# Moving most of the final layer norm's reciprocal square roots from the Pool engine to Newton steps on the Vector engine

A Trainium2 kernel in raw Bass, reviewed for correctness before it was run.

## The reference

~~~python
import numpy as np
import jax
import jax.numpy as jnp
def _softmax(x, axis=-1):
    return jax.nn.softmax(x, axis=axis)
def _gelu(x):
    return jax.nn.gelu(x, approximate=True)
def _silu(x):
    return jax.nn.silu(x)
def _sigmoid(x):
    return jax.nn.sigmoid(x)
def _layernorm(x, axis=-1, eps=1e-05):
    m = jnp.mean(x, axis=axis, keepdims=True)
    v = jnp.var(x, axis=axis, keepdims=True)
    return (x - m) / jnp.sqrt(v + eps)
def _scatter_add(tgt, idx, src, axis=0):
    return tgt.at[idx].add(src)
def _segment_sum(src, seg, n):
    return jax.ops.segment_sum(src, seg, n)
kernel_name = 'mk_seq_postln_d1_jaxref_r8_6560d0'
def setup_inputs(seed: int=0):
    np.random.seed(seed)
    _w = jnp.asarray
    def _L0_attn_setup():
        import jax, jax.numpy as jnp
        import numpy as np
        D_MODEL = 128
        D_STATE = 128
        D_CONV = 4
        EXPAND = 2
        HEADDIM = 64
        D_INNER = EXPAND * D_MODEL
        NHEADS = D_INNER // HEADDIM
        CONV_DIM = D_INNER + 2 * D_STATE
        D_IN_PROJ = 2 * D_INNER + 2 * D_STATE + NHEADS
        EPS = 1e-05
        B, L = (2, 512)
        key = jax.random.key(seed)
        ks = jax.random.split(key, 8)
        return {'x': jax.random.normal(ks[0], (B, L, D_MODEL), dtype=jnp.float32), 'in_proj_w': jax.random.normal(ks[1], (D_MODEL, D_IN_PROJ), dtype=jnp.float32) * 0.02, 'conv_w': jax.random.normal(ks[2], (D_CONV, CONV_DIM), dtype=jnp.float32) * 0.2, 'conv_b': jnp.zeros((CONV_DIM,), dtype=jnp.float32), 'norm_w': jnp.ones((D_INNER,), dtype=jnp.float32), 'out_proj_w': jax.random.normal(ks[3], (D_INNER, D_MODEL), dtype=jnp.float32) * 0.02, 'dt_bias': jax.random.normal(ks[4], (NHEADS,), dtype=jnp.float32) * 0.1, 'A_log': jax.random.normal(ks[5], (NHEADS,), dtype=jnp.float32) * 0.1, 'D': jnp.ones((NHEADS,), dtype=jnp.float32)}
    _L0_attn_in = _L0_attn_setup()
    def _L0_ffn_setup():
        import jax, jax.numpy as jnp
        import numpy as np
        D_MODEL = 128
        HIDDEN = 256
        E_ROUTED = 14
        E_SHARED = 2
        TOP_K = 2
        EPS = 1e-09
        RMS_EPS = 1.1920929e-07
        def _ffn(xn, rw, W1, W2):
            ms = jnp.mean(xn * xn, axis=-1, keepdims=True)
            h = xn * jax.lax.rsqrt(ms + RMS_EPS) * rw
            return jax.nn.silu(h @ W1) @ W2
        key = jax.random.key(seed)
        ks = jax.random.split(key, 9)
        B, T = (2, 128)
        x = jax.random.normal(ks[0], (B, T, D_MODEL), dtype=jnp.float32)
        router_w = jax.random.normal(ks[1], (D_MODEL, E_ROUTED), dtype=jnp.float32) * 0.006
        rms_w = jnp.ones((E_ROUTED, D_MODEL), dtype=jnp.float32)
        w1 = jax.random.normal(ks[2], (E_ROUTED, D_MODEL, HIDDEN), dtype=jnp.float32) * 0.02
        w2 = jax.random.normal(ks[3], (E_ROUTED, HIDDEN, D_MODEL), dtype=jnp.float32) * 0.02
        rms_w_s = jnp.ones((E_SHARED, D_MODEL), dtype=jnp.float32)
        w1_s = jax.random.normal(ks[4], (E_SHARED, D_MODEL, HIDDEN), dtype=jnp.float32) * 0.02
        w2_s = jax.random.normal(ks[5], (E_SHARED, HIDDEN, D_MODEL), dtype=jnp.float32) * 0.02
        return {'x': x, 'router_w': router_w, 'rms_w': rms_w, 'w1': w1, 'w2': w2, 'rms_w_s': rms_w_s, 'w1_s': w1_s, 'w2_s': w2_s}
    _L0_ffn_in = _L0_ffn_setup()
    _d = {'L0_attn_x': _L0_attn_in['x'], 'L0_attn_in_proj_w': _L0_attn_in['in_proj_w'], 'L0_attn_conv_w': _L0_attn_in['conv_w'], 'L0_attn_conv_b': _L0_attn_in['conv_b'], 'L0_attn_norm_w': _L0_attn_in['norm_w'], 'L0_attn_out_proj_w': _L0_attn_in['out_proj_w'], 'L0_attn_dt_bias': _L0_attn_in['dt_bias'], 'L0_attn_A_log': _L0_attn_in['A_log'], 'L0_attn_D': _L0_attn_in['D'], 'L0_ffn_router_w': _L0_ffn_in['router_w'], 'L0_ffn_rms_w': _L0_ffn_in['rms_w'], 'L0_ffn_w1': _L0_ffn_in['w1'], 'L0_ffn_w2': _L0_ffn_in['w2'], 'L0_ffn_rms_w_s': _L0_ffn_in['rms_w_s'], 'L0_ffn_w1_s': _L0_ffn_in['w1_s'], 'L0_ffn_w2_s': _L0_ffn_in['w2_s']}
    _x0 = _d['L0_attn_x']
    _d['L0_attn_x'] = jax.random.normal(jax.random.fold_in(jax.random.key(seed), 1), (8, 1024, 128), dtype=_x0.dtype)
    del _x0
    return _d
def reference(L0_attn_x, L0_attn_in_proj_w, L0_attn_conv_w, L0_attn_conv_b, L0_attn_norm_w, L0_attn_out_proj_w, L0_attn_dt_bias, L0_attn_A_log, L0_attn_D, L0_ffn_router_w, L0_ffn_rms_w, L0_ffn_w1, L0_ffn_w2, L0_ffn_rms_w_s, L0_ffn_w1_s, L0_ffn_w2_s):
    def _L0_attn_ref(x, in_proj_w, conv_w, conv_b, norm_w, out_proj_w, dt_bias, A_log, D):
        import jax, jax.numpy as jnp
        import numpy as np
        D_MODEL = 128
        D_STATE = 128
        D_CONV = 4
        EXPAND = 2
        HEADDIM = 64
        D_INNER = EXPAND * D_MODEL
        NHEADS = D_INNER // HEADDIM
        CONV_DIM = D_INNER + 2 * D_STATE
        D_IN_PROJ = 2 * D_INNER + 2 * D_STATE + NHEADS
        EPS = 1e-05
        B, L = (2, 512)
        Bb, Ll, _ = x.shape
        zxbcdt = jnp.einsum('bld,df->blf', x, in_proj_w)
        z, xBC, dt = jnp.split(zxbcdt, [D_INNER, D_INNER + CONV_DIM], axis=-1)
        xp = jnp.pad(xBC, ((0, 0), (D_CONV - 1, 0), (0, 0)))
        y_conv = conv_b
        for k in range(D_CONV):
            y_conv = y_conv + xp[:, k:k + Ll, :] * conv_w[D_CONV - 1 - k]
        xBC = jax.nn.silu(y_conv)
        x_part, B_part, C_part = jnp.split(xBC, [D_INNER, D_INNER + D_STATE], axis=-1)
        x_heads = x_part.reshape(Bb, Ll, NHEADS, HEADDIM)
        dt = jax.nn.softplus(dt + dt_bias)
        A = -jnp.exp(A_log)
        state0 = jnp.zeros((Bb, NHEADS, HEADDIM, D_STATE), dtype=x.dtype)
        def scan_fn(state, inp):
            dt_t, x_t, B_t, C_t = inp
            decay = jnp.exp(A[None, :] * dt_t)
            state = state * decay[:, :, None, None]
            state = state + (x_t * dt_t[:, :, None])[..., None] * B_t[:, None, None, :]
            y_t = jnp.einsum('bhpn,bn->bhp', state, C_t)
            return (state, y_t)
        _, y_acc = jax.lax.scan(scan_fn, state0, (dt.transpose(1, 0, 2), x_heads.transpose(1, 0, 2, 3), B_part.transpose(1, 0, 2), C_part.transpose(1, 0, 2)))
        y = y_acc.transpose(1, 0, 2, 3).reshape(Bb, Ll, D_INNER)
        y = y + x_part * jnp.repeat(D, HEADDIM)[None, None, :]
        g = y * jax.nn.silu(z)
        g = g * jax.lax.rsqrt(jnp.mean(g ** 2, axis=-1, keepdims=True) + EPS) * norm_w
        return jnp.einsum('bld,df->blf', g, out_proj_w)
    def _L0_ffn_ref(x, router_w, rms_w, w1, w2, rms_w_s, w1_s, w2_s):
        import jax, jax.numpy as jnp
        import numpy as np
        D_MODEL = 128
        HIDDEN = 256
        E_ROUTED = 14
        E_SHARED = 2
        TOP_K = 2
        EPS = 1e-09
        RMS_EPS = 1.1920929e-07
        def _ffn(xn, rw, W1, W2):
            ms = jnp.mean(xn * xn, axis=-1, keepdims=True)
            h = xn * jax.lax.rsqrt(ms + RMS_EPS) * rw
            return jax.nn.silu(h @ W1) @ W2
        B, T, D = x.shape
        N = B * T
        xf = x.reshape(N, D)
        gates = jax.nn.softmax(xf @ router_w, axis=-1)
        top_v, top_i = jax.lax.top_k(gates, TOP_K)
        masked = jnp.zeros_like(gates).at[jnp.arange(N)[:, None], top_i].set(top_v)
        masked = masked / (masked.sum(axis=-1, keepdims=True) + EPS)
        routed = jax.vmap(lambda rw_, W1_, W2_: _ffn(xf, rw_, W1_, W2_))(rms_w, w1, w2)
        routed_out = jnp.einsum('end,ne->nd', routed, masked)
        shared = jax.vmap(lambda rw_, W1_, W2_: _ffn(xf, rw_, W1_, W2_))(rms_w_s, w1_s, w2_s).sum(0)
        return (routed_out + shared).reshape(B, T, D)
    x = L0_attn_x
    x = _layernorm(x + _L0_attn_ref(x, L0_attn_in_proj_w, L0_attn_conv_w, L0_attn_conv_b, L0_attn_norm_w, L0_attn_out_proj_w, L0_attn_dt_bias, L0_attn_A_log, L0_attn_D), axis=-1)
    x = _layernorm(x + _L0_ffn_ref(x, L0_ffn_router_w, L0_ffn_rms_w, L0_ffn_w1, L0_ffn_w2, L0_ffn_rms_w_s, L0_ffn_w1_s, L0_ffn_w2_s), axis=-1)
    return x
_drawn_inputs = setup_inputs
def setup_inputs(seed=0):
    import zlib
    import numpy as np
    out = dict(_drawn_inputs(seed))
    spreads = {'L0_attn_conv_b': (0.0, 0.1),
     'L0_attn_norm_w': (1.0, 0.2),
     'L0_attn_D': (1.0, 0.595),
     'L0_ffn_rms_w': (1.0, 0.6),
     'L0_ffn_rms_w_s': (1.0, 0.6)}
    factors = {'L0_attn_dt_bias': 64.0, 'L0_attn_A_log': 200.0}
    for name, (base, spread) in spreads.items():
        noise = np.random.default_rng([zlib.crc32(name.encode()), seed]).standard_normal(out[name].shape)
        drawn = base * np.exp(spread * noise) if base else spread * noise
        out[name] = jnp.asarray(drawn.astype(out[name].dtype))
    for name, factor in factors.items():
        out[name] = (out[name] * factor).astype(out[name].dtype)
    return out
~~~

## The kernel before

This version passed the check below.

Parts that the change does not touch are left out, as marked.

~~~python
from contextlib import ExitStack
import concourse.bass as bass
from concourse import mybir
F32 = mybir.dt.float32
F32R = mybir.dt.float32r
BF16 = mybir.dt.bfloat16
I32 = mybir.dt.int32
U32 = mybir.dt.uint32
ET = mybir.EngineType
ALU = mybir.AluOpType
ACT = mybir.ActivationFunctionType
AX = mybir.AxisListType
P = 128
BANK = 512
TAPS = 4
TOP_K = 2
LN_EPS = 1e-5
RMS_EPS = 1.1920929e-07
GATE_EPS = 1e-9
A_FLOOR = -200.0
LOG1P_TERMS = 8
AHEAD = 5
HALO_AT = 2
LAG = 16
COMPUTE_SEMAPHORES = (
    "consts", "halo", "state_kept", "xend", "g_rs", "rstd", "row_targets",
    "consts_cast", "w_out_scaled", "rate_negated", "dt_raw_added", "dt_step", "conv", "running", "state",
    "mix", "y_carried", "y_sum", "skip_diag", "gated", "residual", "ln_stats", "shift",
    "logits", "top", "hot", "rows_taken", "shared_added", "w1_scaled", "early_total", "early_table", "table", "slots_turned", "w1_picked",
    "routed_out", "gate", "routed_added",
    "rate", "dt_exp", "chunk_decays", "step_decay", "rows_copied", "xbc_raw", "xbc_silu", "z_silu", "xdt", "g_squares", "bt",
    "gT_copied", "x1", "x2", "xn", "xnT_copied", "hidden_silu", "routed_silu", "gate_exp", "second_scaled",
    "dt_raw", "chunk_sums", "rows_turned", "xbc", "z", "token_major", "gram", "state_add", "y_out", "gT",
    "out_proj", "xnT", "router_out", "rank", "hidden", "down", "slotsT", "routed_hidden", "routed_down",
)
class Once:
    def __init__(self, engine, semaphores):
        self.engine, self.semaphores, self.had = engine, semaphores, {}
    def wait_ge(self, name, value):
        if value > self.had.get(name, 0):
            self.had[name] = value
            self.engine.wait_ge(self.semaphores[name], value)
class BankOrder:
    def __init__(self, banks, uses):
        self.banks, self.uses = banks, uses
        self.place = {use: n for n, use in enumerate(uses)}
    def bank(self, *use):
        return self.banks[self.place[use] % len(self.banks)]
    def before(self, *use):
        n = self.place[use] - len(self.banks)
        return self.uses[n] if n >= 0 else None
def mamba_moe(nc, xT_d, x_d, w_in_d, conv_w_d, conv_b_d, norm_w_d, w_out_d, dt_bias_d, a_log_d,
              d_skip_d, router_d, rms_w_d, w1_d, w2_d, out_d):
    D = xT_d.shape[0]
    TOK = xT_d.shape[1]
    NB = 8
    NC = TOK // P
    CPB = NC // NB
    NT = NC // 4
    TPB = NT // NB
    NH = dt_bias_d.shape[1]
    DI = norm_w_d.shape[1] * P
    HD = DI // NH
    NBLK = conv_b_d.shape[1]
    NE = w1_d.shape[1] // (2 * P)
    NR = router_d.shape[1]
    HB = 2
    NSH = (NE - NR) * HB
    W = 4 * P
    W_IN = w_in_d.shape[1]
    REGION = TOK + P
    SLOT_TILES = (TOP_K * TOK + NR * (P - 1)) // P
    GROUPS = -(-SLOT_TILES // 4)
    NOWHERE = TOP_K * TOK
    ROW = D + 1
    FIRST, LAST = -AHEAD, NC + LAG + 4
    STEPS = ((0, CPB), (CPB, 2 * CPB), (2 * CPB, NC))
    DT_CHAIN = 18
    TURNS = (STEPS[0], STEPS[1], (2 * CPB, 5 * CPB), (5 * CPB, NC))
    GATE_STEPS = 13
    EARLY_EXPERTS, EARLY_ROWS, EARLY_STEPS = 20, 23, 25
    TABLE_EXPERTS, TABLE_ROWS = 27, 34
    NA, NM = 8, 12
    EARLY = (TOP_K * NA * 4 * P - NR * (P - 1)) // P // 8 * 8
    EARLY_GROUPS = EARLY // 4
    LAST_A, LAST_M = (((TOP_K * n * 4 * P + NR * (P - 1)) // P - 1) // 4 for n in (NA, NM))
    ROUTED_AT = [NC + 2, *range(NC + 3, NC + 13, 2), *range(NC + 13, LAST)]
    FILL_AT = EARLY_GROUPS - 2
    TAIL_FROM = LAST_A + 5
    TAIL_BESIDE = min(NM, GROUPS - TAIL_FROM)
    assert TAIL_FROM + NA >= LAST_M + 5
    DT_PARTS = {-3: (STEPS[1], (NC - 8, NC)), **{i - 1: ((c0, c0 + 8),) for i, c0 in enumerate(reversed(range(STEPS[2][0], NC - 8, 8)))}}
    STEPS_FROM = {-2: 1, max(DT_PARTS) + 1: 2}
    DECAYS_AT = {-2: 0, max(DT_PARTS): 1, 11: 2}
    dispatched = nc.dram_tensor("dispatched", [(NR + 1) * REGION, D + 1], F32, kind="Internal").ap()
    decay_rows = nc.dram_tensor("decay_rows", [NC * NH, P], F32, kind="Internal").ap()
    returned = nc.dram_tensor("returned", [TOP_K * TOK, D], F32, kind="Internal").ap()
    def at(i, lo, n):
        return 0 <= i - lo < n
    def due(i, n):
        t = (i - n) // 4
        return t if (i - n) % 4 == 0 and 0 <= t < NT else None
    def steps_range(c):
        return 0 if c < STEPS[0][1] else 1 if c < STEPS[1][1] else 2
    def kept_upto(c):
        return c + 1 - (c // CPB + 1)
    def shared_units(i):
        return [i - LAG] if 0 <= i - LAG < NC + 4 else []
    def conv_unit(i, ahead):
        u = i + ahead
        return u if 0 <= u < NT * NBLK else None
    def slot_tiles(gr):
        return range(4 * gr, min(4 * gr + 4, SLOT_TILES))
    def pairs_of(gr):
        return range(2 * gr, (slot_tiles(gr)[-1] // 2) + 1)
    def tiles_upto(gr, ring):
        return 4 * (gr // ring) + len(slot_tiles(gr))
    def routed_step(i):
        return ROUTED_AT.index(i) if i in ROUTED_AT else None
    GROUPS_IN_LOOP = len(ROUTED_AT) - 2
    def tail_step(gr):
        return gr - TAIL_FROM if 0 <= gr - TAIL_FROM < TAIL_BESIDE else None
    TAIL_SETS = [(t, t + 2) for t in range(0, NT - 2, 2)] + [(NT - 2, NT - 1), (NT - 1, NT)]
    def turns_of(group):
        return [n for n, (c0, c1) in enumerate(TURNS) if STEPS[group][0] <= c0 < STEPS[group][1]]
    act_uses, dve_uses = [], []
    for i in range(FIRST, LAST):
        if i in DECAYS_AT:
            act_uses += [("turn", n) for n in turns_of(DECAYS_AT[i])]
            act_uses += [("sums", 3 * DECAYS_AT[i] + n) for n in range(3)]
        if at(i, 1, NC):
            act_uses.append(("z", i - 1))
        if at(i, 0, NC):
            act_uses.append(("xb", i))
        if conv_unit(i, AHEAD) is not None:
            act_uses.append(("xbc", conv_unit(i, AHEAD)))
        if at(i, 4, NC):
            act_uses.append(("gT", i - 4))
        act_uses += [("hidden", u) for u in shared_units(i) if u < NC]
        if due(i, 12) is not None:
            act_uses.append(("xnT", due(i, 12)))
        if due(i, 13) is not None:
            dve_uses.append(("router", due(i, 13)))
        if due(i, 15) is not None:
            dve_uses.append(("rank", due(i, 15)))
# ... lines 146 to 162 left out
    with ExitStack() as ctx:
        def sb(name, shape, dt=F32):
            return ctx.enter_context(nc.sbuf_tensor(name, shape, dt))
# ... lines 166 to 250 left out
        NHID = 2 * NSH - 1
        hid = [sb(f"hid{i}", [P, W]) for i in range(NHID)]
        dt_raw, dt_s, dt_p, dt_q = (hid[i][:, 0:NC * NH].rearrange("p (c h) -> p c h", h=NH) for i in range(4))
        banks = [ctx.enter_context(nc.psum_tensor(f"bank{i}", [P, BANK], F32)) for i in range(8)]
        act_ring, dve_ring = BankOrder(banks[0:3], act_uses), BankOrder(banks[3:6], dve_uses)
        proj_bank, down_bank = banks[6], banks[7]
        def carver(area):
            at = [0]
            def carve(n):
                at[0] += n
                return area[:, at[0] - n:at[0]]
            return carve, at
        slots_in = [sb(f"slots_in{i}", [P, 4, ROW]) for i in range(7)]
        carve, used = carver(xT[:])
        slots_out = [carve(W) for _ in range(3)]
        slotsT = [carve(W) for _ in range(3)]
        w1_now = [carve(HB * P) for _ in range(8)]
        gexp = carve(NC * NR).rearrange("p (c r) -> p c r", c=NC)
        AREA_UNITS = 4 * -(-used[0] // W)
        carve, _ = carver(raw[:].rearrange("p k i -> p (k i)"))
        hidden_r = [carve(W) for _ in range(4)]
        carve, _ = carver(xT[:, 12 * W:16 * W])
        picked = [[carve(W) for _ in range(TOP_K)] for _ in range(2)] + [[hid[2 * i + k][:] for k in range(TOP_K)] for i in range(3)]
        picked = [[a.rearrange("p (c d) -> p c d", c=4) for a in pair] for pair in picked]
        fill_row = sb("fill_row", [P, NR], I32)
        count_i = sb("count_i", [P, 2 * NR], I32)
        TPE, TP = EARLY // 8, -(-(SLOT_TILES - EARLY) // 8)
        tile_no = sb("tile_no", [TP, 8])
        tile_no_i = sb("tile_no_i", [TP, 8], I32)
        expert_early = sb("expert_early", [TPE, 8], I32)
        row_early = sb("row_early", [TPE, 8], I32)
        expert_late = sb("expert_late", [TP, 8], I32)
        row_late = sb("row_late", [TP, 8], I32)
        early_of, ceil_a = (sb(n, [P, NR]) for n in ("early_of", "ceil_a"))
        seg_row, seg_len = (sb(n, [P, 3, NR]) for n in ("seg_row", "seg_len"))
        carve, _ = carver(raw[:].rearrange("p k i -> p (k i)"))
        lower_a = carve(NR * NR).rearrange("p (a b) -> p a b", a=NR)
        past_a, in_a = (carve(8 * NR)[0:TPE, :].rearrange("p (n r) -> p n r", r=NR) for _ in range(2))
        rows_a, full_a, base_a, end_a, row_base_a = (carve(NR) for _ in range(5))
        t_expert_a, t_row_a = (carve(8)[0:TPE, :] for _ in range(2))
        carve, _ = carver(x_third[:].rearrange("p n i -> p (n i)"))
        lower = carve(NR * NR).rearrange("p (a b) -> p a b", a=NR)
        before = carve(3 * NR * NR).rearrange("p (s a b) -> p s a b", s=3, a=NR)
        seg_base, seg_end, seg_row0 = (carve(3 * NR).rearrange("p (s r) -> p s r", s=3) for _ in range(3))
        seg_sum = carve(3)
        in_any, t_segment, t_wrap, t_row = (carve(8)[0:TP, :] for _ in range(4))
        carve, _ = carver(mix[0][:].rearrange("p h i -> p (h i)"))
        is_past = carve(24 * NR)[0:TP, :].rearrange("p (n r) -> p n r", r=3 * NR)
        rows_all, tiles_all = (carve(2 * NR).rearrange("p (s r) -> p s r", s=2) for _ in range(2))
        carve, _ = carver(mix[1][:].rearrange("p h i -> p (h i)"))
        is_in = carve(24 * NR)[0:TP, :].rearrange("p (n r) -> p n r", r=3 * NR)
        span = CPB * P
        small_params = (
# ... lines 304 to 313 left out
        S = {n: ctx.enter_context(nc.semaphore(n)) for n in (*COMPUTE_SEMAPHORES, *dma_semaphores)}
        block = ctx.enter_context(nc.Block())
        N_CONSTS = 20
        flat = lambda ap: ap.rearrange("p h i -> p (h i)")
        heads = lambda ap: ap.rearrange("p (h e) -> p h e", h=NH)
        per_head = lambda s: s.unsqueeze(2).to_broadcast([P, NH, HD])
        w1_v = w1_d.rearrange("p (e f) -> p e f", e=NE)
# ... lines 321 to 342 left out
        def xbc_free(on, t, k):
            t -= 3 if k < DI // P else 2
            if t >= 0:
                on.wait_ge("y_out" if k != 2 else "gram", 4 * t + 4)
                if k < 3:
                    on.wait_ge("token_major", 4 * t + 4)
        @block.sync
        def sync_program(e):
# ... lines 351 to 375 left out
            def pick(m):
                b = m % len(picked)
                on.wait_ge("routed_added", 5 * (m - len(picked) + 1))
                for k in range(TOP_K):
                    src = returned[k * TOK + m * W:k * TOK + (m + 1) * W, :].rearrange("(c p) d -> p c d", p=P)
# ... lines 381 to 439 left out
        def pool_program(e):
            on = Once(e, S)
            def const(made):
                made.then_inc(S["consts"])
            const(e.memset(ones[:], 1.0))
            const(e.memset(neg_half[:], -0.5))
# ... lines 446 to 455 left out
            const(e.memset(filler[:, 0:D], 0.0))
            const(e.iota(filler[:, D:ROW].bitcast(I32), pattern=[[0, 1]], base=NOWHERE, channel_multiplier=0))
            const(e.iota(expert_no_i[:], pattern=[[1, NR]], base=0, channel_multiplier=0))
            const(e.iota(tile_no_i[:], pattern=[[1, 8]], base=0, channel_multiplier=8))
# ... lines 460 to 463 left out
            const(e.tensor_copy(ident_heads[:], ident[:].unsqueeze(1).to_broadcast([P, NH, P])))
            def power(dst, src, mul, add, signal, made):
                e.tensor_scalar(dst, src, mul, add, ALU.mult, ALU.add).then_inc(S[signal])
                on.wait_ge(signal, made + 1)
                e.tensor_tensor(dst, dst, neg_half[:, 0:src.shape[1]], ALU.pow).then_inc(S[signal])
            def halos(t, k, taps):
                on.wait_ge("conv", taps)
                two = slice(k, k + 2)
                if t % TPB == 0:
                    e.memset(raw[:, two, 0:TAPS - 1], 0.0).then_inc(S["halo"])
                else:
                    e.tensor_copy(raw[:, two, 0:TAPS - 1], raw[:, two, W:W + TAPS - 1]).then_inc(S["halo"])
            def scale_x(c):
                h = c % 2
                on.wait_ge("xdt", NH * c + NH)
                on.wait_ge("chunk_decays", 3 * steps_range(c) + 3)
                on.wait_ge("state_add", c - 1)
                e.tensor_tensor(xend[h][:].rearrange("p (n s e) -> p n s e", s=2, e=HD), xdt[c % len(xdt)][:].rearrange("p n (s e) -> p n s e", e=HD)[:, :, 0:3:2, :],
                                outof[:, c, :].rearrange("p (n s) -> p n s", s=2).unsqueeze(3).to_broadcast([P, DI // P, 2, HD]), ALU.mult).then_inc(S["xend"])
            def return_rows(gr):
                b, sb_ = gr % len(slots_out), gr % len(slots_in)
                on.wait_ge("routed_out", gr + 1)
                on.wait_ge(f"slots_in{sb_}", 16 * tiles_upto(gr, len(slots_in)))
                for n in range(len(slot_tiles(gr))):
                    e.indirect_dma_start(returned, bass.IndirectOffsetOnAxis(ap=slots_in[sb_][:, n, D:ROW].bitcast(U32), axis=0),
                                         slots_out[b][:, n * P:(n + 1) * P], None, bounds_check=NOWHERE - 1,
                                         oob_is_err=False).then_inc(S[f"returned{b}"], 16)
            def last_scales(s):
                for n, (t0, t1) in enumerate(TAIL_SETS):
                    if t1 == s + 1:
                        on.wait_ge("ln_stats", 8 * (NT + s) + 8)
                        on.wait_ge("shift", NT)
                        of = rstd[:, t0:t1, 0, :]
                        e.tensor_scalar(of, mv[:, 4 * t0:4 * t1, 1].rearrange("p (t c) -> p t c", c=4), 1.0, LN_EPS, ALU.mult, ALU.add).then_inc(S["rstd"])
                        on.wait_ge("rstd", 3 * NT + 2 * n + 1)
                        e.tensor_tensor(of, of, neg_half[:, 0:4 * (t1 - t0)].rearrange("p (t c) -> p t c", c=4), ALU.pow).then_inc(S["rstd"])
            halos(0, 0, 0)
            halos(0, 2, 0)
            for i in range(FIRST, LAST):
                u = conv_unit(i, AHEAD - HALO_AT)
                if u is not None and u % 2:
                    t, k = divmod(u, NBLK)
                    if t + 1 < NT:
                        halos(t + 1, k - 1, 3 * u + 3)
                t = due(i, 8)
                if t is not None:
                    on.wait_ge("g_squares", 4 * t + 4)
                    power(g_rs[:, 4 * t:4 * t + 4], g_ss[:, 4 * t:4 * t + 4], 1.0 / DI, LN_EPS, "g_rs", 2 * t)
                t = due(i, 9)
                if t is not None:
                    var = mv[:, 4 * t:4 * t + 4, 1]
                    on.wait_ge("ln_stats", 8 * t + 8)
                    e.tensor_scalar(spread[:, t, 0], var, 1.0, LN_EPS, ALU.mult, ALU.add).then_inc(S["rstd"])
                    e.tensor_scalar(spread[:, t, 1], var, 1.0 + RMS_EPS, RMS_EPS * LN_EPS, ALU.mult, ALU.add).then_inc(S["rstd"])
                    on.wait_ge("rstd", 3 * t + 2)
                    e.tensor_tensor(rstd[:, t].rearrange("p k c -> p (k c)"), spread[:, t].rearrange("p k c -> p (k c)"), neg_half[:], ALU.pow).then_inc(S["rstd"])
                t = due(i, 11)
                if t is not None:
                    if t >= 3:
                        on.wait_ge(f"dispatched{(t - 3) % 2}", ((t - 3) // 2 + 1) * 128)
                        on.wait_ge("xnT", t - 2)
                    e.iota(rows[t % 3][:, :, :, D:ROW].bitcast(I32).rearrange("p k c o -> p k (c o)"), pattern=[[TOK, TOP_K], [P, 4]],
                           base=4 * t * P, channel_multiplier=1).then_inc(S["row_targets"])
                c = i - 2
                if at(i, 2, NC) and c % CPB:
                    on.wait_ge("state", c)
                    on.wait_ge("chunk_decays", 3 * steps_range(c) + 3)
                    e.tensor_tensor(heads(state_kept[:]), heads(state[(c - 1) % 2][:]), per_head(whole[:, c, :]), ALU.mult).then_inc(S["state_kept"])
                if at(i, 1, NC):
                    scale_x(i - 1)
                for n in range(4):
                    t = due(i, 17 + n)
                    if t is not None:
                        per = 4 if t == NT - 1 else 2
                        for m in range(n * per, min((n + 1) * per, 8)):
                            k, c4 = divmod(m, 4)
                            on.wait_ge("rows_taken", 6 * t + 6)
                            on.wait_ge("xn", 5 * t + 5)
                            on.wait_ge("row_targets", t + 1)
                            e.indirect_dma_start(dispatched, bass.IndirectOffsetOnAxis(ap=row_u[t % 2][:, m:m + 1], axis=0),
                                                 rows[t % 3][:, k, c4, :], None).then_inc(S[f"dispatched{t % 2}"], 16)
                n = routed_step(i)
                if n is not None and n >= 2:
                    return_rows(n - 2)
            for gr in range(GROUPS_IN_LOOP, GROUPS):
                return_rows(gr)
                s = tail_step(gr)
                if s is not None:
                    last_scales(s)
            for s in range(TAIL_BESIDE, NT):
                last_scales(s)
        @block.tensor
        def tensor_program(e):
            on = Once(e, S)
            def act_bank(*use):
                if (was := act_ring.before(*use)) is not None:
                    on.wait_ge(*released(was))
                return act_ring.bank(*use)
            def dve_bank(*use):
                if (was := dve_ring.before(*use)) is not None:
                    on.wait_ge(*released(was))
                    if was[0] == "gram" and was[1] < NC:
                        on.wait_ge("mix", was[1] + 1)
                return dve_ring.bank(*use)
            def dt_raws(c0, c1):
                on.wait_ge("w_in_loaded", 16)
                on.wait_ge("dt_raw_added", 1 if c1 == NC else steps_range(c0))
                for c in reversed(range(c0, c1)):
                    on.wait_ge(f"xT{c // CPB}_loaded", 16)
                    e.matmul(down_bank[:, c * NH:c * NH + P], xT[:, c * P:(c + 1) * P], w_in[:, W_IN - P:], start=True, stop=True).then_inc(S["dt_raw"])
            def chunk_sums(group):
# ... lines 575 to 577 left out
                for n in turns_of(group):
                    t0, t1 = TURNS[n]
                    on.wait_ge("step_decay", group + 1)
                    bank = act_bank("turn", n)
                    e.transpose(bank[0:(t1 - t0) * NH, 0:P], step_decay[:, t0:t1, :].rearrange("p c h -> p (c h)"), ident[:]).then_inc(S["rows_turned"])
                for n, lhs in enumerate((upto, beyond, ones)):
                    bank = act_bank("sums", 3 * group + n)
                    e.matmul(bank[:, 0:(c1 - c0) * NH], lhs[:], a_log_step[:, c0:c1, :].rearrange("p c h -> p (c h)"),
# ... lines 586 to 747 left out
        def scalar_program(e):
# ... lines 749 to 757 left out
            def chunk_decays(group):
# ... lines 759 to 762 left out
                for n in turns_of(group):
                    t0, t1 = TURNS[n]
                    on.wait_ge("rows_turned", n + 1)
                    e.activation(decay_turned[0:(t1 - t0) * NH, n, 1:P], act_ring.bank("turn", n)[0:(t1 - t0) * NH, 1:P], ACT.Copy).then_inc(S["rows_copied"])
                for n, dst in enumerate((into, outof, whole)):
                    on.wait_ge("chunk_sums", 3 * group + n + 1)
                    e.activation(dst[:, c0:c1, :].rearrange("p c h -> p (c h)"), act_ring.bank("sums", 3 * group + n)[:, 0:(c1 - c0) * NH],
                                 ACT.Exp).then_inc(S["chunk_decays"])
            def normalise(t, signal):
                for c in range(4):
                    e.activation(x[:, 4 * t + c, :], x[:, 4 * t + c, :], ACT.Identity, scale=rstd[:, t, 0, c:c + 1], bias=shift[:, t, 0, c:c + 1]).then_inc(S[signal])
            def routed_silu(gr):
                on.wait_ge("early_table", EARLY_STEPS)
# ... lines 776 to 782 left out
            def by_token(s):
                scaled = (s,) if s < NM else (NM, NM + 1) if s == NM else (s + 1,)
                for m in scaled:
                    if m < NT:
                        b = m % len(picked)
                        on.wait_ge(f"picked{b}", 32 * (m // len(picked) + 1))
                        on.wait_ge("gate", GATE_STEPS)
                        for c in range(4):
                            e.activation(picked[b][1][:, c, :], picked[b][1][:, c, :], ACT.Copy, scale=pick_v[:, 4 * m + c, 1:2]).then_inc(S["second_scaled"])
                if 0 <= s - 2 < NT:
                    on.wait_ge("shift", NT + s - 1)
                    normalise(s - 2, "x2")
            dt_exp(0)
            for i in range(FIRST, LAST):
# ... lines 797 to 850 left out
                if t is not None:
                    buf = rows[t % 3]
                    on.wait_ge("shift", t + 1)
                    if t >= 3:
                        on.wait_ge(f"dispatched{(t - 3) % 2}", ((t - 3) // 2 + 1) * 128)
                        on.wait_ge("xnT", t - 2)
                    for c in range(4):
                        e.activation(buf[:, 0, c, 0:D], x[:, 4 * t + c, :], ACT.Identity, scale=rstd[:, t, 1, c:c + 1], bias=shift[:, t, 1, c:c + 1]).then_inc(S["xn"])
                    on.wait_ge("xn", 5 * t + 4)
                    e.activation(buf[:, 1, :, 0:D], buf[:, 0, :, 0:D], ACT.Copy).then_inc(S["xn"])
# ... lines 861 to 869 left out
            for gr in range(GROUPS_IN_LOOP, GROUPS):
                if gr == GROUPS_IN_LOOP:
                    on.wait_ge("gate", 6)
                    e.activation(gexp[:], gexp[:], ACT.Exp).then_inc(S["gate_exp"])
                    e.activation(pick_v[:], pick_v[:], ACT.Exp).then_inc(S["gate_exp"])
# ... lines 875 to 882 left out
        def vector_program(e):
            on = Once(e, S)
            on.wait_ge("consts", N_CONSTS)
            e.tensor_copy(ones_b[:], ones[:]).then_inc(S["consts_cast"])
            e.tensor_scalar(next_row[0][:], expert_no, float(REGION), None, ALU.mult).then_inc(S["consts_cast"])
            on.wait_ge("d_skip_loaded", 16)
            for h in range(NH):
                half = slice(h * HD % P, h * HD % P + HD)
                e.tensor_scalar(skip_diag[half, h * HD // P, :], ident[half, :], d_skip[half, h:h + 1], None, ALU.mult).then_inc(S["skip_diag"])
            on.wait_ge("rate", 1)
            e.tensor_scalar(a_rate[:], a_rate[:], -1.0, None, ALU.mult).then_inc(S["rate_negated"])
            def steps_of(group):
                c0, c1 = STEPS[group]
                cut = slice(c0, c1)
                on.wait_ge("dt_bias_loaded", 16)
                on.wait_ge("dt_raw", c1 + 8 if group == 1 else c1)
                from_bank = down_bank[:, c0 * NH + P - NH:c1 * NH + P - NH].rearrange("p (c h) -> p c h", h=NH)
                e.tensor_tensor(dt_raw[:, cut, :], from_bank, dt_bias[:].unsqueeze(1).to_broadcast([P, c1 - c0, NH]), ALU.add).then_inc(S["dt_raw_added"])
# ... lines 901 to 942 left out
            def ln_stats(t, n):
# ... lines 944 to 946 left out
                for j, c in enumerate(range(4 * t, 4 * t + 4)):
                    on.wait_ge("ln_stats", 8 * n + j + 1)
                    e.bn_aggr(mv[:, c, :], bn[:, c, :]).then_inc(S["ln_stats"])
                    yield
            def ln_shift(t, norms, made):
                on.wait_ge("rstd", made)
                mean = mv[:, 4 * t:4 * t + 4, 0].unsqueeze(1).to_broadcast([P, norms, 4])
                e.scalar_tensor_tensor(shift[:, t, 0:norms], mean, -1.0, rstd[:, t, 0:norms], ALU.mult, ALU.mult).then_inc(S["shift"])
            def conv_taps(u):
                t, k = divmod(u, NBLK)
# ... lines 957 to 959 left out
                for n in range(TAPS - 1):
                    on.wait_ge("conv", 3 * u + n if n else 0)
                    e.scalar_tensor_tensor(o, r[:, n:n + W], conv_w[:, k, TAPS - 1 - n:TAPS - n], o, ALU.mult, ALU.add).then_inc(S["conv"])
                    yield
# ... lines 964 to 974 left out
            def next_state(c):
                bank = dve_ring.bank("gram", c + 2)
                on.wait_ge("state_add", c + 1)
                on.wait_ge("y_out", c)
                on.wait_ge("state_kept", kept_upto(c - 1) if c else 0)
                if c % CPB == 0:
                    e.tensor_copy(state[c % 2][:], bank[:, 0:DI]).then_inc(S["state"])
# ... lines 982 to 984 left out
            def gate_y(c):
# ... lines 986 to 988 left out
                if c % CPB:
# ... lines 990 to 992 left out
                    on.wait_ge("y_carried", kept_upto(c))
                    e.tensor_tensor(y_inside[:], bank[:, 0:DI], y_carried[:], ALU.add).then_inc(S["y_sum"])
                    yield
                    on.wait_ge("y_sum", kept_upto(c))
                on.wait_ge("z_silu", c + 1)
                on.wait_ge("gT", c - 1)
                on.wait_ge("g_squares", c - 1)
                e.tensor_tensor(g[c % len(g)][:], y_inside[:] if c % CPB else bank[:, 0:DI], zs[c % len(zs)][:], ALU.mult).then_inc(S["gated"])
                yield
            def choose(t):
# ... lines 1003 to 1028 left out
            def rows_to_take(t):
# ... lines 1030 to 1034 left out
                if t in (NA, NM):
                    e.tensor_copy(total_a[:] if t == NA else totals[:, 0], now[:]).then_inc(S["early_total"])
                    yield
                e.tensor_tensor(row_of[:], bank[:, 0:4 * NR].rearrange("p (c r) -> p c r", r=NR), now[:].unsqueeze(1).to_broadcast([P, 4, NR]), ALU.add).then_inc(S["rows_taken"])
# ... lines 1039 to 1052 left out
                yield
            def tiles_in(dst, rows, n, more, step, sem, made):
                step(e.tensor_scalar(count_i[:, 0:n], rows, float(more), None, ALU.add))
                yield
                on.wait_ge(sem, made + 1)
                step(e.tensor_scalar(count_i[:, 0:n], count_i[:, 0:n], P.bit_length() - 1, None, ALU.arith_shift_right))
                yield
                on.wait_ge(sem, made + 2)
                step(e.tensor_copy(dst, count_i[:, 0:n]))
                yield
            def early_table():
                def step(made):
                    made.then_inc(S["early_table"])
                of8 = tile_no[0:TPE, :].unsqueeze(2).to_broadcast([TPE, 8, NR])
                by_tile = lambda a: a[0:TPE, :].unsqueeze(1).to_broadcast([TPE, 8, NR])
# ... lines 1068 to 1121 left out
            def tables():
                now = next_row[NT % 2]
                by_expert = expert_no.unsqueeze(1)
                def step(made):
                    made.then_inc(S["table"])
                on.wait_ge("rows_taken", 6 * NT)
                on.wait_ge("early_table", EARLY_STEPS)
# ... lines 1129 to 1208 left out
            def routed_group(gr):
# ... lines 1210 to 1216 left out
                cols = slice(0, len(slot_tiles(gr)) * P)
                e.tensor_copy(slots_out[b][:, cols], dve_ring.bank("down", gr)[:, cols]).then_inc(S["routed_out"])
            def gates_before():
                best = top_v[:, :, 0:1]
                e.tensor_tensor(rms_of[:], rstd[:, :, 0, :], rstd[:, :, 1, :], ALU.mult).then_inc(S["gate"])
                e.tensor_tensor(gexp[:], logits[:], best.to_broadcast([P, NC, NR]), ALU.subtract).then_inc(S["gate"])
                e.tensor_tensor(pick_v[:], top_v[:, :, 0:TOP_K], best.to_broadcast([P, NC, TOP_K]), ALU.subtract).then_inc(S["gate"])
                on.wait_ge("gate", 3)
                e.tensor_tensor(rms_of[:], rms_of[:], spread[:, :, 1, :], ALU.mult).then_inc(S["gate"])
                rms_by_chunk = rms_of[:].rearrange("p t c -> p (t c)").unsqueeze(2)
                on.wait_ge("gate", 4)
                e.tensor_tensor(gexp[:], gexp[:], rms_by_chunk.to_broadcast([P, NC, NR]), ALU.mult).then_inc(S["gate"])
                e.tensor_tensor(pick_v[:], pick_v[:], rms_by_chunk.to_broadcast([P, NC, TOP_K]), ALU.mult).then_inc(S["gate"])
            def gates_behind():
                on.wait_ge("gate_exp", 2)
                e.tensor_reduce(gsum[:], gexp[:], AX.X, ALU.add).then_inc(S["gate"])
                on.wait_ge("gate", 7)
                e.reciprocal(gsum[:], gsum[:]).then_inc(S["gate"])
                on.wait_ge("gate", 8)
                e.tensor_tensor(pick_v[:], pick_v[:], gsum[:].unsqueeze(2).to_broadcast([P, NC, TOP_K]), ALU.mult).then_inc(S["gate"])
                on.wait_ge("gate", 9)
                e.tensor_reduce(gden[:], pick_v[:], AX.X, ALU.add).then_inc(S["gate"])
                on.wait_ge("gate", 10)
                e.tensor_scalar(gden[:], gden[:], GATE_EPS, None, ALU.add).then_inc(S["gate"])
                on.wait_ge("gate", 11)
                e.reciprocal(gden[:], gden[:]).then_inc(S["gate"])
                on.wait_ge("gate", 12)
                e.tensor_tensor(pick_v[:], pick_v[:], gden[:].unsqueeze(2).to_broadcast([P, NC, TOP_K]), ALU.mult).then_inc(S["gate"])
            def by_token(t):
                if t < NT:
                    b = t % len(picked)
                    on.wait_ge(f"picked{b}", 32 * (t // len(picked) + 1))
                    on.wait_ge("shared_added", t + 1)
                    on.wait_ge("gate", GATE_STEPS)
                    for n in range(4):
                        c = 4 * t + n
                        e.scalar_tensor_tensor(x[:, c, :], picked[b][0][:, n, :], pick_v[:, c, 0:1], x[:, c, :], ALU.mult, ALU.add).then_inc(S["routed_added"])
                    on.wait_ge("second_scaled", 4 * t + 4)
                    on.wait_ge("routed_added", 5 * t + 4)
                    e.tensor_tensor(x[:, 4 * t:4 * t + 4, :], x[:, 4 * t:4 * t + 4, :], picked[b][1], ALU.add).then_inc(S["routed_added"])
                    on.wait_ge("routed_added", 5 * t + 5)
                    run(ln_stats(t, NT + t))
                for n, (t0, t1) in enumerate(TAIL_SETS):
                    if t1 == t:
                        for u in range(t0, t1):
                            ln_shift(u, 1, 3 * NT + 2 * n + 2)
            later = steps_of(0)
            next(later)
            for i in range(FIRST, LAST):
                if i in DECAYS_AT:
                    run(later)
                if i in STEPS_FROM:
                    later = steps_of(STEPS_FROM[i])
                    next(later)
                if i == NC - 2:
                    later = early_table()
                if i == 0:
                    on.wait_ge("w_out_loaded", 16)
                    on.wait_ge("norm_w_loaded", 16)
                    for k in range(DI // P):
                        e.tensor_scalar(w_out[:, k, :], w_out[:, k, :], norm_w[:, k:k + 1], None, ALU.mult).then_inc(S["w_out_scaled"])
                if i == 8:
                    on.wait_ge("w1_loaded", 16)
                    on.wait_ge("rms_w_loaded", 16)
# ... lines 1281 to 1293 left out
                if due(i, 16) is not None:
                    chains.append(rows_to_take(due(i, 16)))
                in_turn(chains, later, 2 if i < 0 else 1)
                if i == 4 * (NT - 1) + 16:
                    tables()
# ... lines 1299 to 1311 left out
                for u in shared_units(i):
                    if u >= 4 and u % 4 == 3:
                        t = (u - 4) // 4
                        on.wait_ge("down", 4 * t + 4)
                        on.wait_ge("x1", 4 * t + 4)
                        e.tensor_tensor(x[:, 4 * t:4 * t + 4, :], down_bank[:].rearrange("p (c d) -> p c d", c=4), x[:, 4 * t:4 * t + 4, :], ALU.add).then_inc(S["shared_added"])
                if i == NC + 2:
# ... lines 1319 to 1341 left out
def kernel(**inputs):
# ... lines 1343 to 1375 left out
    args = [nc.dram_tensor(n + "_dram", v.shape, F32, kind="ExternalInput").ap() for n, v in arrays.items()]
    out = nc.dram_tensor("out_dram", (P, chunks, d), F32, kind="ExternalOutput").ap()
# ... lines 1378 to 1382 left out
~~~

## The change

The final layer norm used to send each tail set's variance to Pool for a `pow`, and Vector then waited for the result before it made the shift. For the sets that finish beside the routed groups, Vector now computes the reciprocal square root itself in a new `roots` function. It takes an integer bit-shift guess, runs three Newton steps in scratch carved from the dead `y_inside`, and then writes `shift`. Pool keeps only the later sets, after all its row returns, so its DMA issue no longer stalls on statistics.

~~~diff
--- before.py
+++ after.py
@@ -26,9 +26,9 @@
     "consts", "halo", "state_kept", "xend", "g_rs", "rstd", "row_targets",
     "consts_cast", "w_out_scaled", "rate_negated", "dt_raw_added", "dt_step", "conv", "running", "state",
     "mix", "y_carried", "y_sum", "skip_diag", "gated", "residual", "ln_stats", "shift",
     "logits", "top", "hot", "rows_taken", "shared_added", "w1_scaled", "early_total", "early_table", "table", "slots_turned", "w1_picked",
-    "routed_out", "gate", "routed_added",
+    "routed_out", "gate", "routed_added", "last_rstd",
     "rate", "dt_exp", "chunk_decays", "step_decay", "rows_copied", "xbc_raw", "xbc_silu", "z_silu", "xdt", "g_squares", "bt",
     "gT_copied", "x1", "x2", "xn", "xnT_copied", "hidden_silu", "routed_silu", "gate_exp", "second_scaled",
     "dt_raw", "chunk_sums", "rows_turned", "xbc", "z", "token_major", "gram", "state_add", "y_out", "gT",
     "out_proj", "xnT", "router_out", "rank", "hidden", "down", "slotsT", "routed_hidden", "routed_down",
@@ -120,8 +120,11 @@
     GROUPS_IN_LOOP = len(ROUTED_AT) - 2
     def tail_step(gr):
         return gr - TAIL_FROM if 0 <= gr - TAIL_FROM < TAIL_BESIDE else None
     TAIL_SETS = [(t, t + 2) for t in range(0, NT - 2, 2)] + [(NT - 2, NT - 1), (NT - 1, NT)]
+    SETS_BESIDE = sum(t1 < TAIL_BESIDE for _, t1 in TAIL_SETS)
+    ROOT_STEPS = 12
+    ROOT_GUESS = 0x5F3759DF
     def turns_of(group):
         return [n for n, (c0, c1) in enumerate(TURNS) if STEPS[group][0] <= c0 < STEPS[group][1]]
     act_uses, dve_uses = [], []
     for i in range(FIRST, LAST):
@@ -272,8 +275,11 @@
         carve, _ = carver(xT[:, 12 * W:16 * W])
         picked = [[carve(W) for _ in range(TOP_K)] for _ in range(2)] + [[hid[2 * i + k][:] for k in range(TOP_K)] for i in range(3)]
         picked = [[a.rearrange("p (c d) -> p c d", c=4) for a in pair] for pair in picked]
         fill_row = sb("fill_row", [P, NR], I32)
+        carve, _ = carver(y_inside[:])
+        root_v, root_y, root_t = (carve(8) for _ in range(3))
+        root_i = carve(8).bitcast(I32)
         count_i = sb("count_i", [P, 2 * NR], I32)
         TPE, TP = EARLY // 8, -(-(SLOT_TILES - EARLY) // 8)
         tile_no = sb("tile_no", [TP, 8])
         tile_no_i = sb("tile_no_i", [TP, 8], I32)
@@ -488,9 +494,9 @@
                     e.indirect_dma_start(returned, bass.IndirectOffsetOnAxis(ap=slots_in[sb_][:, n, D:ROW].bitcast(U32), axis=0),
                                          slots_out[b][:, n * P:(n + 1) * P], None, bounds_check=NOWHERE - 1,
                                          oob_is_err=False).then_inc(S[f"returned{b}"], 16)
             def last_scales(s):
-                for n, (t0, t1) in enumerate(TAIL_SETS):
+                for n, (t0, t1) in enumerate(TAIL_SETS[SETS_BESIDE:]):
                     if t1 == s + 1:
                         on.wait_ge("ln_stats", 8 * (NT + s) + 8)
                         on.wait_ge("shift", NT)
                         of = rstd[:, t0:t1, 0, :]
@@ -546,12 +552,9 @@
                 if n is not None and n >= 2:
                     return_rows(n - 2)
             for gr in range(GROUPS_IN_LOOP, GROUPS):
                 return_rows(gr)
-                s = tail_step(gr)
-                if s is not None:
-                    last_scales(s)
-            for s in range(TAIL_BESIDE, NT):
+            for s in range(TAIL_BESIDE - 1, NT):
                 last_scales(s)
         @block.tensor
         def tensor_program(e):
             on = Once(e, S)
@@ -1241,9 +1244,32 @@
                 on.wait_ge("gate", 11)
                 e.reciprocal(gden[:], gden[:]).then_inc(S["gate"])
                 on.wait_ge("gate", 12)
                 e.tensor_tensor(pick_v[:], pick_v[:], gden[:].unsqueeze(2).to_broadcast([P, NC, TOP_K]), ALU.mult).then_inc(S["gate"])
+            def roots(n, t0, t1):
+                w, made = 4 * (t1 - t0), ROOT_STEPS * n
+                def step(k, instruction):
+                    instruction.then_inc(S["last_rstd"])
+                    on.wait_ge("last_rstd", made + k)
+                of = rstd[:, t0:t1, 0, :]
+                by_tile = lambda a: a[:, 0:w].rearrange("p (t c) -> p t c", c=4)
+                v, half = by_tile(root_v), by_tile(root_t)
+                on.wait_ge("gate", 1)
+                on.wait_ge("x1", 4 * NT)
+                step(1, e.tensor_scalar(v, mv[:, 4 * t0:4 * t1, 1].rearrange("p (t c) -> p t c", c=4), LN_EPS, None, ALU.add))
+                step(2, e.tensor_scalar(root_i[:, 0:w], root_v[:, 0:w].bitcast(I32), 1, None, ALU.arith_shift_right))
+                step(3, e.tensor_scalar(root_y[:, 0:w].bitcast(I32), root_i[:, 0:w], -1.0, float(ROOT_GUESS), ALU.mult, ALU.add))
+                for k in range(3):
+                    last = of if k == 2 else by_tile(root_y)
+                    step(4 + 3 * k, e.tensor_tensor(half, by_tile(root_y), by_tile(root_y), ALU.mult))
+                    step(5 + 3 * k, e.scalar_tensor_tensor(half, half, -0.5, v, ALU.mult, ALU.mult))
+                    step(6 + 3 * k, e.scalar_tensor_tensor(last, half, 1.5, by_tile(root_y), ALU.add, ALU.mult))
+                for u in range(t0, t1):
+                    e.scalar_tensor_tensor(shift[:, u, 0, :], mv[:, 4 * u:4 * u + 4, 0], -1.0, rstd[:, u, 0, :], ALU.mult, ALU.mult).then_inc(S["shift"])
             def by_token(t):
+                for n, (t0, t1) in enumerate(TAIL_SETS[:SETS_BESIDE]):
+                    if t1 == t:
+                        roots(n, t0, t1)
                 if t < NT:
                     b = t % len(picked)
                     on.wait_ge(f"picked{b}", 32 * (t // len(picked) + 1))
                     on.wait_ge("shared_added", t + 1)
@@ -1255,9 +1281,9 @@
                     on.wait_ge("routed_added", 5 * t + 4)
                     e.tensor_tensor(x[:, 4 * t:4 * t + 4, :], x[:, 4 * t:4 * t + 4, :], picked[b][1], ALU.add).then_inc(S["routed_added"])
                     on.wait_ge("routed_added", 5 * t + 5)
                     run(ln_stats(t, NT + t))
-                for n, (t0, t1) in enumerate(TAIL_SETS):
+                for n, (t0, t1) in enumerate(TAIL_SETS[SETS_BESIDE:]):
                     if t1 == t:
                         for u in range(t0, t1):
                             ln_shift(u, 1, 3 * NT + 2 * n + 2)
             later = steps_of(0)
~~~

## The check

The check is the build for the chip, then a run in the instruction-level simulator with its race detector on. The run must end, and the outputs must be finite and agree with the reference within bounds. The ways it can end:

A. it passes
B. a data race: two accesses to the same memory (SBUF, PSUM or DRAM) that nothing orders, a PSUM bank conflict among them
C. a semaphore race: a wait that different increments can meet, or an increment or clear that is not ordered with a wait and can change what the wait sees
D. deadlock or hang: instructions wait on each other for ever, whether the build finds the cycle, the simulator stops, or the run times out
E. NaN or inf turns up in an output or on the way
F. wrong values: finite, but they differ from the reference by more than the check allows
G. a read of memory that was never written or still holds another tile's data, or an access out of bounds
H. the build refuses the kernel: no space, an operand or instruction that the hardware rules do not allow, or a check of the builder such as low-precision accumulation
I. the chip stops the program with an error

## The review, before the run

**Numbers.** NC=64, NT=16, GROUPS=36, GROUPS_IN_LOOP=11, TAIL_FROM=24 and TAIL_BESIDE=12. `TAIL_SETS` has nine entries. Those with `t1 < 12` end at 2, 4, 6, 8 and 10, so `SETS_BESIDE` is 5. Pool keeps (10,12), (12,14), (14,15) and (15,16).

**Statistics into `roots` (least trust).** Step 1 reads `mv[:, 4 * t0:4 * t1, 1]`, which Vector's own `bn_aggr` writes.
- The old reader was Pool, behind `on.wait_ge("ln_stats", 8 * (NT + s) + 8)`. `roots` waits only for `gate` 1 and `x1` 64.
- Vector has already seen both values: `gate` 13 in `by_token(0)`, and `x1` 64 in the last `shared_added` step. `Once` therefore emits nothing.
- For the set ending at t1=2, the last statistics are `ln_stats(1, 17)`. Its aggregations wait for 137 to 140 and raise the count to 141 through 144. The highest value Vector has waited for is 140, and `roots` needs 144.
- `roots` runs at the top of `by_token(t1)`, before tile t1's own statistics could raise the observed count. All four aggregations of tile t1-1 are therefore unacknowledged when step 1 reads them. This recurs for all five sets.
- Only group work on Vector lies between. The visible part of `routed_group` is a PSUM copy. An omitted same-step dependency could close the gap transitively, but no shown line does.
- The Trainium skill's VectorE page says a same-engine read-after-write needs a semaphore, though it also notes that one intervening operation cured the measured stale read. The values may therefore be right in practice.
- This kernel waits on its own engine between `bn_stats` and `bn_aggr`, at `rows_taken` 6*NT in `tables`, and after every `roots` step. A race detector that requires this would flag step 1.

**Other reads and writes of `rstd` and `shift`.** Old readers of row 0 are the first normalisation on Scalar, the first `ln_shift` and `rms_of`. The observed `x1` 64 and `gate` 13 cover all three. Scalar's second normalisation waits for `shift`, raised after step 12 has been waited for. Safe.

**Scratch in `y_inside`.** Four carves of 8 use 32 columns. The last reader is `gated` for chunk 63, which precedes `x1` 64 through the gT transpose and output projection. Successive sets reuse the scratch only after step 12. Safe in the visible code.

**Counts.** Each set makes 3+9=12 `last_rstd` increments, matching `ROOT_STEPS`, and `made = 12 * n` follows. Pool's `rstd` starts at 48, and its first remaining set waits for 49 and reaches 50. Vector asks for `3 * NT + 2 * n + 2` = 50 with the same renumbering. `shift` still rises once per tile, in order. Safe.

**Progress.** Scalar at s=2 needs `shift` 17, and Vector gives it at the start of `by_token(2)` without needing Scalar's work of that step. Pool's s=11 set follows `return_rows(35)`, whose `routed_out` 36 precedes `by_token(11)`. Scalar scales `picked` for s=12 before it waits for the shift. No cycle.

**Shapes and types.** Every early set has w=8, and the `[P, 2, 4]` views agree. The integer shift form is already used by `tiles_in`. All operands start at partition 0, and none is in PSUM.

**Numerics.** The guess is subtracted in fp32, which rounds the bit pattern to about 128 units, roughly 1e-5 relative. Three steps of y·(1.5 − 0.5·v·y²) take a guess error of about 3.4% down to fp32 rounding. `LN_EPS` is added first. Safe.

Chances: A 0.30, B 0.61, C 0.02, D 0.02, E 0.005, F 0.015, G 0.01, H 0.015, I 0.005.

Forecast: B.

## The result

The version failed with a data race.

~~~text
RaceCondition: Single-core race (core 0)
READ(mv) without proper synchronization with prior op WRITE(mv) which is DVE instruction #1433, but this READ is only synchronized with DVE instructions through #1432.
Prior Instruction I-14926 : DVE BNStatsAggregate wait:S[ln_stats]>=137 out=[dt.float32@mv_set+8:[[128, 128], [1, 2]]] in=[dt.float32@bn_set+24:[[384, 128], [1, 6]]]  update:S[ln_stats]++1
Current Instruction I-14985 : DVE TensorScalarPtr out=[dt.float32@y_inside_set:[[256, 128], [1, 8]]] in=[dt.float32@mv_set+1:[[128, 128], [2, 8]], 0.00001] op0=AluOpType.add reverse0=False op1=AluOpType.bypass reverse1=False apply_transpose=False is_tensor_scalar_addr=False is_scalar_tensor_tensor=False is_tensor_tensor_scan=False negate_second_output=False  update:S[last_rstd]++1
~~~

## The repair

A later version passed the same check. Against the failing version:

~~~diff
--- before.py
+++ after.py
@@ -1247,18 +1247,19 @@
                 e.tensor_tensor(pick_v[:], pick_v[:], gden[:].unsqueeze(2).to_broadcast([P, NC, TOP_K]), ALU.mult).then_inc(S["gate"])
             def roots(n, t0, t1):
                 w, made = 4 * (t1 - t0), ROOT_STEPS * n
                 def step(k, instruction):
                     instruction.then_inc(S["last_rstd"])
                     on.wait_ge("last_rstd", made + k)
                 of = rstd[:, t0:t1, 0, :]
                 by_tile = lambda a: a[:, 0:w].rearrange("p (t c) -> p t c", c=4)
                 v, half = by_tile(root_v), by_tile(root_t)
+                on.wait_ge("ln_stats", 8 * (NT + t1))
                 on.wait_ge("gate", 1)
                 on.wait_ge("x1", 4 * NT)
                 step(1, e.tensor_scalar(v, mv[:, 4 * t0:4 * t1, 1].rearrange("p (t c) -> p t c", c=4), LN_EPS, None, ALU.add))
                 step(2, e.tensor_scalar(root_i[:, 0:w], root_v[:, 0:w].bitcast(I32), 1, None, ALU.arith_shift_right))
                 step(3, e.tensor_scalar(root_y[:, 0:w].bitcast(I32), root_i[:, 0:w], -1.0, float(ROOT_GUESS), ALU.mult, ALU.add))
                 for k in range(3):
                     last = of if k == 2 else by_tile(root_y)
                     step(4 + 3 * k, e.tensor_tensor(half, by_tile(root_y), by_tile(root_y), ALU.mult))
                     step(5 + 3 * k, e.scalar_tensor_tensor(half, half, -0.5, v, ALU.mult, ALU.mult))
~~~

## Why

**The fault.** The first step of `roots` reads the variances that Vector has just written, and no wait covers the last four writes:

`step(1, e.tensor_scalar(v, mv[:, 4 * t0:4 * t1, 1].rearrange("p (t c) -> p t c", c=4), LN_EPS, None, ALU.add))`

Before it stand only `on.wait_ge("gate", 1)` and `on.wait_ge("x1", 4 * NT)`. Neither concerns `ln_stats`. Vector had already waited for values at least as large, so `Once` emits nothing. The printed TensorScalarPtr accordingly carries no wait.

**Which trip.** The reader's input is `mv_set+1:[[128, 128], [2, 8]]`. It starts at chunk 0 and takes eight variances, so t0 is 0 and t1 is 2: the first tail set. Its output in `y_inside_set` is `root_v`. The writer's output starts at `mv_set+8`. Each chunk holds two values, so that is chunk 4, the first chunk of tile 1.

**The arithmetic.** Tile 1's second pass is `ln_stats(t, NT + t)` with n = 17, and each pass raises the semaphore by 8. It begins at 136. Four statistics instructions take it to 140 and four aggregations to 144. The aggregations wait for `8 * n + j + 1`, which is 137, 138, 139 and 140. The printed wait `S[ln_stats]>=137` is the first of these.

The highest value Vector has waited for is therefore 140, which vouches for the last statistics instruction but for no aggregation of tile 1. This fits the message: the flagged aggregation is #1433, and the read is synchronised only through #1432. That #1432 is the fourth statistics instruction is inferred from the counts, because the lines that issue those four are left out.

`roots` is called at the top of `by_token(2)`, before tile 2's own statistics raise what Vector has waited for. Whatever runs on Vector between `by_token(1)` and that point did not close the gap, as the message shows.

**What the move dropped.** The same read used to be Pool's, in `last_scales`, behind `on.wait_ge("ln_stats", 8 * (NT + s) + 8)`. With s = 1 that is 144. The line stayed on Pool for the later sets but was not carried into `roots`.

**The repair.** One line was added: `on.wait_ge("ln_stats", 8 * (NT + t1))`. For t1 = 2, 4, 6, 8 and 10 it asks for 144, 160, 176, 192 and 208, exactly the count after the last aggregation of tile t1-1. Each value is four above the last one Vector waited for, so `Once` cannot drop it.

This cures the fault, because the read now starts only after the writes have signalled. It cannot hang, because all four increments come from instructions earlier in Vector's own program. The wait also precedes the later read of the means in the `shift` instructions. Everything else in the printed repair is unchanged context, and the repaired version passed the same check.

**Not settled.** The run stopped at the first set. That sets two to five would be flagged too is what the same counts suggest, but it was not run, and part of the work between their steps is in lines left out. Nor is it shown that the values were ever wrong.

## On a chip

Stale variances are possible on a chip, but nothing shown demonstrates them. The Trainium skill's VectorE page reports stale data when one Vector instruction reads what the previous one wrote without a semaphore, and says that one intervening Vector instruction removed the staleness. In the flagged pair three more aggregations come between write and read; what lies between the last aggregation and the read is partly in lines left out, so the chip may well give right values while nothing guarantees them.

## The review in hindsight

The review was right and named the exact instruction. What decided it was checking what Vector had itself waited for rather than what it had issued: "The highest value Vector has waited for is 140, and `roots` needs 144." It took the first set, noticed that `roots` runs before tile t1's own statistics, and compared the new waits with Pool's old one. The tool's 137 and its #1433 against #1432 match that count.

It left 0.30 for a pass. The doubts it names are that an omitted dependency between `by_token(1)` and `by_token(2)` might have closed the gap transitively, and that the detector might not ask for a wait on the engine's own writes. The lines left out made that a fair reserve, and the message settles both: nothing there closed the gap, and the detector does ask for the wait. Its statement that the gap recurs for all five sets agrees with the counts but was not tested by the run.

## What to carry to other kernels

When work moves from one engine to another, list every wait the old engine made for each operand and carry each one over or show what replaces it, including those on results the new engine produces itself. Program order on Vector is not a completion signal: the VectorE page of the Trainium skill says that the pipeline drain does not make a same-engine read-after-write safe, and the race detector flagged the lack of one here even with other Vector instructions in between. With a helper that skips waits already met, compare the highest value actually waited for with the count after the last write; here 140 against 144 was the whole fault.
